# A change to a kernel

A Trainium2 kernel in Tile for eight cores. Each change is traced through the code before it is run; then its result is given, and at the end why.

## The inputs

From the reference program:

~~~python
kernel_name = 'mk_prb_d1_jaxref_r8_b4c78d'
~~~

The reference program's inputs, by name, type and shape, before any split over the cores:

~~~text
L0_attn_x: bfloat16 [1, 1024, 512]
L0_attn_in_proj_w: bfloat16 [18560, 512]
L0_attn_conv_w: bfloat16 [10240, 1, 4]
L0_attn_conv_b: bfloat16 [10240]
L0_attn_dt_bias: bfloat16 [128]
L0_attn_A_log: bfloat16 [128]
L0_attn_D: bfloat16 [128]
L0_attn_norm_w: bfloat16 [8192]
L0_attn_out_proj_w: bfloat16 [512, 8192]
L0_ffn_base_W: bfloat16 [512, 512]
L0_ffn_router_W: bfloat16 [8, 512]
L0_ffn_lora_A: bfloat16 [8, 512, 16]
L0_ffn_lora_B: bfloat16 [8, 16, 512]
~~~

## The kernel

This version passes the check below. Lines that stand in the diff are not repeated here, as marked.

~~~python
from concourse import mybir
import concourse.bass as bass
from concourse.kernels.custom_comms.mesh import tile_mesh_einops_device, tile_mesh_allgather_device
BF = mybir.dt.bfloat16
F32 = mybir.dt.float32
AF = mybir.ActivationFunctionType
OP = mybir.AluOpType
AX = mybir.AxisListType
GRP = [list(range(8))]
# ... lines 10 to 15 stand in the diff
        "L0_attn_dt_bias": (ax,),
        "L0_attn_A_log": (ax,),
        "L0_attn_D": (ax,),
        "L0_attn_norm_w": (ax,),
        "L0_attn_out_proj_w": (None, ax),
        "L0_ffn_base_W": (ax, None),
        "L0_ffn_lora_B": (None, None, ax),
    }
def kernel(tc, ins, outs):
    nc = tc.nc
    out = outs[0]
    x = ins["L0_attn_x"]
    W = ins["L0_attn_in_proj_w"]
    pid = nc.sync.partition_id()
    with (
        tc.sbuf_pool(name="cst", bufs=1) as cst,
        tc.sbuf_pool(name="wk", bufs=2) as wk,
        tc.psum_pool(name="pm", bufs=2) as pm,
        tc.psum_pool(name="pd", bufs=1) as pd,
        tc.tile_pool(name="dr", bufs=1, space=bass.MemoryType.DRAM) as dr,
# ... lines 36 to 51 stand in the diff
        stage = cst.tile([NST, 128], BF, name="stage")
        cb = ins["L0_attn_conv_b"]
        cw = ins["L0_attn_conv_w"]
        cwst = cst.tile([10, 128, 4], BF, name="cwst")
        for (r0, n, off, mul) in ((0, 8, 0, 1024), (8, 1, 8192, 128), (9, 1, 9216, 128)):
            nc.sync.dma_start(out=stage[r0:r0 + n, :], in_=cb[bass.ds(pid * mul + off, n * 128)].rearrange("(a c) -> a c", c=128))
            nc.sync.dma_start(out=cwst[r0:r0 + n, :, :], in_=cw[bass.ds(pid * mul + off, n * 128), 0, :].rearrange("(a c) k -> a c k", c=128))
        nc.sync.dma_start(out=stage[10:18, :], in_=ins["L0_attn_norm_w"][:].rearrange("(a c) -> a c", c=128))
        Dst = cst.tile([8, 2], BF, name="Dst")
        nc.sync.dma_start(out=Dst[:], in_=ins["L0_attn_D"][:].rearrange("(a c) -> a c", c=2))
        alog = cst.tile([128, 16], BF, name="alog")
        dtb = cst.tile([128, 16], BF, name="dtb")
        nc.scalar.dma_start(out=alog[:], in_=ins["L0_attn_A_log"][None, :].to_broadcast([128, 16]))
        nc.scalar.dma_start(out=dtb[:], in_=ins["L0_attn_dt_bias"][None, :].to_broadcast([128, 16]))
        rst = cst.tile([8, 512], BF, name="rst")
        nc.scalar.dma_start(out=rst[:], in_=ins["L0_ffn_router_W"][:, :])
        for k in range(4):
            nc.scalar.dma_start(
                out=WX[:, k, 0:128].rearrange("p (e r) -> p e r", e=8),
                in_=ins["L0_ffn_lora_A"][:, 128 * k:128 * k + 128, :].rearrange("e p r -> p e r"),
            )
        lB = cst.tile([128, 64], BF, name="lB")
        nc.scalar.dma_start(out=lB[:], in_=ins["L0_ffn_lora_B"][:, :, :].rearrange("e r c -> (e r) c"))
        xcol = cst.tile([128, NZ, 64], BF, name="xcol")
        nc.sync.dma_start(out=xcol[:], in_=x[0, :, bass.ds(pid * 64, 64)].rearrange("(z p) c -> p z c", p=128))
        ident = cst.tile([128, 128], BF, name="ident")
        nc.gpsimd.memset(ident[:], 1.0)
        nc.gpsimd.affine_select(out=ident[:], in_=ident[:], pattern=[[-1, 128]], compare_op=OP.is_equal, fill=0.0, base=0, channel_multiplier=1)
        mhalf = cst.tile([128, 2], F32, name="mhalf")
        nc.gpsimd.memset(mhalf[:], -0.5)
        epst = cst.tile([128, 1], F32, name="epst")
        nc.gpsimd.memset(epst[:], EPS)
        tri = cst.tile([128, 128], F32, name="tri")
        nc.gpsimd.memset(tri[:], 1.0)
        nc.gpsimd.affine_select(out=tri[:], in_=tri[:], pattern=[[1, 128]], compare_op=OP.is_ge, fill=0.0, base=0, channel_multiplier=-1)
        trig = cst.tile([128, 128], F32, name="trig")
        nc.gpsimd.memset(trig[:], 1.0)
        nc.gpsimd.affine_select(out=trig[:], in_=trig[:], pattern=[[-1, 128]], compare_op=OP.is_gt, fill=0.0, base=0, channel_multiplier=1)
        ones32 = cst.tile([128, 128], F32, name="ones32")
        nc.gpsimd.memset(ones32[:], 1.0)
        ones1 = cst.tile([128, 1], BF, name="ones1")
        nc.gpsimd.memset(ones1[:], 1.0)
# ... lines 94 to 117 stand in the diff
            s = slice(32 * g, 32 * g + 32)
# ... lines 119 to 127 stand in the diff
                st = wk.tile([128, 6], F32, name="st")
                nc.vector.bn_stats(out=st[:], in_=x_sb[:, 2 * q + j, :])
# ... lines 130 to 211 stand in the diff
            ps = mmps()
            for k in range(4):
# ... lines 214 to 269 stand in the diff
            nc.vector.tensor_reduce(out=km[:], in_=key[:], axis=AX.X, op=OP.max)
# ... lines 271 to 283 stand in the diff
            nc.vector.tensor_tensor(s1[:], s1[:], bc(w1), op=OP.mult)
# ... lines 285 to 412 stand in the diff
~~~

## The check

Each version is built for the chip and then run in the instruction-level simulator with its race detector on. The run must end, and the outputs must be finite and agree with the reference within bounds. A version can fail by a data race, a semaphore race, a deadlock, NaN or inf, wrong values, a read of memory that it has not written, or a refusal by the build. The simulator fills memory that was never written with NaN and refuses most reads of bytes that still belong to an earlier tile. Tile gives a tile its slot at its first write; tiles of one tag take their slots in the order in which the code first writes them, while other ready work may be reordered; a deadlock over slots is found when the kernel is built.

## Change 1, to the kernel above

~~~diff
--- before.py
+++ after.py
@@ -10,6 +10,7 @@
 EPS = 1e-5
 NB, TB = 4, 256
 NZ = 8
+NBIG = 9
 def input_shard_spec():
     ax = ("core_a", "core_b", "hbm")
     return {
@@ -36,16 +37,17 @@
     ):
         def mmps(dtype=F32, n=512):
             return pm.tile([128, n], dtype, tag="mm", name="mm")
-        def osps(dtype=F32, n=512):
-            return pm.tile([128, n], dtype, tag="os", name="os")
+        def big():
+            return wk.tile([128, 2590], BF, tag="big", name="big", bufs=NBIG)
         x_sb = cst.tile([128, NZ, 512], BF, name="x_sb")
         for q in range(4):
             nc.scalar.dma_start(out=x_sb[:, 2 * q:2 * q + 2, :], in_=x[0, 256 * q:256 * q + 256, :].rearrange("(q p) d -> p q d", p=128))
         WT = cst.tile([128, 4, 2304], BF, name="WT")
         WX = cst.tile([128, 4, 224], BF, name="WX")
+        for a, n in ((0, 256), (256, 256), (512, 512)):
+            nc.sync.dma_start_transpose(out=WT[:, :, a:a + n], in_=W[bass.ds(pid * 1024 + (8192 + a), n), :])
         nc.sync.dma_start_transpose(out=WT[:, :, 1024:1152], in_=W[bass.ds(pid * 128 + 16384, 128), :])
         nc.sync.dma_start_transpose(out=WT[:, :, 1152:1280], in_=W[bass.ds(pid * 128 + 17408, 128), :])
-        nc.sync.dma_start_transpose(out=WT[:, :, 0:1024], in_=W[bass.ds(pid * 1024 + 8192, 1024), :])
         nc.sync.dma_start_transpose(out=WX[:, :, 192:208], in_=W[bass.ds(pid * 16 + 18432, 16), :])
         nc.sync.dma_start_transpose(out=WX[:, :, 128:192], in_=ins["L0_ffn_base_W"][:, :])
         NST = 10 + 8
@@ -94,24 +96,6 @@
         pref = cst.tile([128, 8], F32, name="pref")
         for e in range(8):
             nc.gpsimd.memset(pref[:, e:e + 1], float(8 - e))
-        La = cst.tile([128, 2, NZ, 128], BF, name="La")
-        nc.gpsimd.memset(La[0:64], 0.0)
-        nc.gpsimd.memset(La[64:128], 1.0)
-        for lh in range(2):
-            nc.gpsimd.affine_select(out=La[0:64, lh, 0, :], in_=La[0:64, lh, 0, :], pattern=[[-1, 128]], compare_op=OP.is_ge, fill=-3.0e38, base=64 * lh, channel_multiplier=1)
-        nc.gpsimd.tensor_copy(La[0:64, :, 1:NZ, :], La[0:64, :, 0:1, :].to_broadcast([64, 2, NZ - 1, 128]))
-        oh = cst.tile([128, 128], BF, name="oh")
-        nc.gpsimd.tensor_copy(oh[0:64, 0:64], ident[0:64, 0:64])
-        nc.gpsimd.tensor_copy(oh[0:64, 64:128], ident[0:64, 0:64])
-        nc.gpsimd.memset(oh[64:128, :], -1.0)
-        nc.gpsimd.affine_select(out=oh[64:128, 0:16], in_=oh[64:128, 0:16], pattern=[[-3, 16]], compare_op=OP.is_ge, fill=0.0, base=-3, channel_multiplier=1)
-        nc.gpsimd.affine_select(out=oh[64:128, 0:16], in_=oh[64:128, 0:16], pattern=[[3, 16]], compare_op=OP.is_ge, fill=0.0, base=5, channel_multiplier=-1)
-        Ras = []
-        for i in range(3):
-            Ra = cst.tile([128, 16, 128], BF, name=f"Ra{i}")
-            nc.gpsimd.tensor_copy(Ra[0:64], oh[0:64, None, :].to_broadcast([64, 16, 128]))
-            nc.gpsimd.tensor_copy(Ra[64:128], oh[64:128, 0:16, None].to_broadcast([64, 16, 128]))
-            Ras.append(Ra)
         dmod = cst.tile([128, 32], BF, name="dmod")
         nc.gpsimd.memset(dmod[:], 1.0)
         for g in range(4):
@@ -119,9 +103,8 @@
             nc.gpsimd.affine_select(out=dmod[s, :], in_=dmod[s, :], pattern=[[-1, 32]], compare_op=OP.is_equal, fill=0.0, base=0, channel_multiplier=1)
         sel = cst.tile([128, 4, 4, 32], BF, name="sel")
         nc.gpsimd.tensor_copy(sel[:], ident[:].rearrange("p (i r) -> p i r", i=4)[:, :, None, :].to_broadcast([128, 4, 4, 32]))
-        xn = x_sb
         xnT = cst.tile([128, 4, NZ * 128], BF, name="xnT")
-        for q in range(4):
+        def ln_stats(q):
             mv = wk.tile([128, 2, 2], F32, name="mv")
             rs = wk.tile([128, 2], F32, name="rs")
             for j in range(2):
@@ -130,82 +113,99 @@
                 nc.vector.bn_aggr(out=mv[:, j, :], in_=st[:])
             nc.vector.tensor_scalar(rs[:], mv[:, :, 1], EPS, None, op0=OP.add)
             nc.gpsimd.tensor_tensor(rs[:], rs[:], mhalf[:], op=OP.pow)
+            return mv, rs
+        def ln_norm(q, mv, rs):
             for j in range(2):
                 t = 2 * q + j
-                nc.vector.tensor_scalar(xn[:, t, :], x_sb[:, t, :], mv[:, j, 0:1], rs[:, j:j + 1], op0=OP.subtract, op1=OP.mult)
-                nc.sync.dma_start_transpose(out=xnT[:, :, 128 * t:128 * t + 128], in_=xn[:, t, :])
-            if q == 0:
-                nc.sync.dma_start_transpose(out=WT[:, :, 1280:2304], in_=W[bass.ds(pid * 1024, 1024), :])
-        WoT = cst.tile([128, 8, 512], BF, name="WoT")
-        nc.sync.dma_start_transpose(out=WoT[:], in_=ins["L0_attn_out_proj_w"][:, :])
-        pp = osps(BF, 1024)
-        nc.tensor.transpose(out=pp[:, 0:NST], in_=stage[:], identity=ident[:NST, :NST])
-        Dex = cst.tile([8, 2, 64], BF, name="Dex")
-        nc.vector.tensor_copy(Dex[:], Dst[:, :, None].to_broadcast([8, 2, 64]))
-        nc.tensor.transpose(out=pp[:, 18:26], in_=Dex[:].rearrange("p a b -> p (a b)"), identity=ident[:8, :8])
-        for k in range(4):
-            nc.tensor.transpose(out=pp[:, 32 + 10 * k:42 + 10 * k], in_=cwst[:, :, k], identity=ident[:10, :10])
-        for k in range(4):
-            nc.tensor.transpose(out=pp[:, 80 + 8 * k:88 + 8 * k], in_=rst[:, 128 * k:128 * k + 128], identity=ident[:8, :8])
-        par = cst.tile([128, 26], F32, name="par")
-        nc.vector.tensor_copy(par[:], pp[:, 0:26])
-        nc.vector.tensor_copy(WX[:, :, 208:216], pp[:, 80:112].rearrange("p (k e) -> p k e", k=4))
-        cwc = cst.tile([128, 4, 10], BF, name="cwc")
-        nc.vector.tensor_copy(cwc[:], pp[:, 32:72].rearrange("p (k c) -> p k c", k=4))
-        pw = osps()
-        for i in range(4):
-            nc.tensor.matmul(pw[:, 40 * i:40 * i + 40], lhsT=sel[:, i, :, :], rhs=cwc[:], start=True, stop=True)
-        W4 = cst.tile([128, 10, 4], BF, name="W4")
-        for k in range(4):
-            s = slice(32 * k, 32 * k + 32)
-            nc.vector.tensor_copy(W4[s, :, :].rearrange("p c i -> p i c"), pw[s, 0:160].rearrange("p (i k c) -> p i k c", i=4, k=4)[:, :, k, :])
-        CW = cst.tile([128, 40, 32], BF, name="CW")
-        nc.vector.tensor_tensor(CW[:], W4[:].rearrange("p c i -> p (c i)")[:, :, None].to_broadcast([128, 40, 32]), dmod[:, None, :].to_broadcast([128, 40, 32]), op=OP.mult)
-        dgD = cst.tile([128, 8, 128], BF, name="dgD")
-        for ct in range(8):
-            nc.vector.tensor_scalar(dgD[:, ct, :], ident[:], par[:, 18 + ct:19 + ct], None, op0=OP.mult)
-        WoS = WoT
-        u = cst.tile([128, 10, 3 + 1024], BF, name="u")
-        nc.gpsimd.memset(u[:, :, 0:3], 0.0)
+                nc.vector.tensor_scalar(x_sb[:, t, :], x_sb[:, t, :], mv[:, j, 0:1], rs[:, j:j + 1], op0=OP.subtract, op1=OP.mult)
+                pt_ = mmps(BF, 512)
+                for k in range(4):
+                    nc.tensor.transpose(out=pt_[:, 128 * k:128 * k + 128], in_=x_sb[:, t, 128 * k:128 * k + 128], identity=ident[:])
+                nc.scalar.activation(xnT[:, :, 128 * t:128 * t + 128], pt_[:].rearrange("p (k t) -> p k t", k=4), AF.Copy)
+        us = {}
         hsc = {}
         sg = {}
-        def phaseA_u(b):
+        xTs = {}
+        BT = cst.tile([128, NB, 2, 128], BF, name="BT")
+        GRPS = ((0, 4), (4, 4), (8, 2))
+        def pair():
+            return pd.tile([128, 4, TB], F32, tag="df", name="df")
+        def ph_u(b):
             t0 = TB * b
-            for cp in (4, 0, 1, 2, 3):
-                ps = mmps()
-                for j in range(2):
-                    ct = 2 * cp + j
+            u = big()[:].rearrange("p (c t) -> p c t", c=10)
+            us[b] = u
+            if b == 0:
+                nc.gpsimd.memset(u[:, :, 0:3], 0.0)
+            else:
+                nc.gpsimd.tensor_copy(u[:, :, 0:3], us[b - 1][:, :, TB:TB + 3])
+            for c0, n in GRPS:
+                ps = pair()
+                for j in range(n):
+                    ct = c0 + j
                     for k in range(4):
-                        nc.tensor.matmul(ps[:, 256 * j:256 * j + 256], lhsT=WT[:, k, 128 * ct:128 * ct + 128], rhs=xnT[:, k, t0:t0 + TB], start=(k == 0), stop=(k == 3))
-                nc.scalar.activation(u[:, 2 * cp:2 * cp + 2, 3 + t0:3 + t0 + TB], ps[:].rearrange("p (j t) -> p j t", j=2), AF.Copy)
-        def phaseA_conv(b):
+                        nc.tensor.matmul(ps[:, j, :], lhsT=WT[:, k, 128 * ct:128 * ct + 128], rhs=xnT[:, k, t0:t0 + TB], start=(k == 0), stop=(k == 3))
+                nc.scalar.activation(u[:, c0:c0 + n, 3:3 + TB], ps[:, 0:n, :], AF.Copy)
+        stks = {}
+        def ph_stk(b):
+            u = us[b]
+            for i in range(4):
+                st_ = big()
+                sv = st_[:, 0:2560].rearrange("p (c t) -> p c t", c=10)
+                stks[b, i] = sv
+                for k in range(4):
+                    nc.sync.dma_start(out=sv[32 * k:32 * k + 32, :, :], in_=u[32 * i:32 * i + 32, :, k:k + TB])
+        def ph_conv(b):
+            h = wk.tile([128, 10, TB], BF, name="hsc", bufs=4)
+            hsc[b] = h
+            for c0, n in (GRPS[2], GRPS[0], GRPS[1]):
+                ps = pair()
+                for j in range(n):
+                    ct = c0 + j
+                    for i in range(4):
+                        nc.tensor.matmul(ps[32 * i:32 * i + 32, j, :], lhsT=CW[:, 4 * ct + i, :], rhs=stks[b, i][:, ct, :], start=True, stop=True, tile_position=(0, 32 * i))
+                for j in range(n):
+                    ct = c0 + j
+                    nc.scalar.activation(h[:, ct, :], ps[:, j, :], AF.Silu, bias=par[:, ct:ct + 1])
+        def ph_xT(b):
+            h = hsc[b]
+            nc.sync.dma_start_transpose(out=BT[:, b, :, :], in_=h[:, 8, :])
+            xT = big()[:, 0:2048].rearrange("p (c t) -> p c t", c=16)
+            xTs[b] = xT
+            nc.sync.dma_start_transpose(out=xT, in_=h[:, 0:8, :].rearrange("p c t -> p (c t)"))
+        CBs = {}
+        def ph_cb(b):
+            h = hsc[b]
+            for zz in range(2):
+                cs = slice(128 * zz, 128 * zz + 128)
+                pc = mmps()
+                nc.tensor.matmul(pc[:, 0:128], lhsT=h[:, 8, cs], rhs=h[:, 9, cs], start=True, stop=True)
+                cb_ = wk.tile([128, 128], BF, name="CBm", bufs=8)
+                nc.vector.tensor_copy(cb_[:], pc[:, 0:128])
+                CBs[2 * b + zz] = cb_
+        xdts = {}
+        xws = {}
+        def ph_xdt(b):
+            for zz in range(2):
+                z = 2 * b + zz
+                xv = xTs[b].rearrange("p (c z) q -> p c z q", z=2)[:, :, zz, :].rearrange("p c (e q) -> p c e q", e=2)
+                xdt = wk.tile([128, 16, 64], BF, name="xdt", bufs=8)
+                xdts[z] = xdt
+                nc.vector.tensor_tensor(xdt[:].rearrange("p (c e) q -> p c e q", e=2), xv, dt[:, z, :].rearrange("p (c e) -> p c e", e=2)[:, :, :, None].to_broadcast([128, 8, 2, 64]), op=OP.mult)
+                if z < NZ - 1:
+                    xw = wk.tile([128, 16, 64], BF, name="xw", bufs=4)
+                    xws[z] = xw
+                    nc.gpsimd.tensor_tensor(xw[:], xdt[:], ex3[:, 0, z, :, None].to_broadcast([128, 16, 64]), op=OP.mult)
+        def ph_gate(b):
             t0 = TB * b
-            stk = wk.tile([128, 4, 10, TB], BF, name="stk", bufs=1)
-            for i in range(4):
-                for k in range(4):
-                    nc.sync.dma_start(out=stk[32 * k:32 * k + 32, i, :, :], in_=u[32 * i:32 * i + 32, :, t0 + k:t0 + k + TB])
-            h = wk.tile([128, 10, TB], BF, name="hsc")
-            hsc[b] = h
-            for cp in (4, 0, 1, 2, 3):
-                ps = mmps()
-                for j in range(2):
-                    ct = 2 * cp + j
-                    for i in range(4):
-                        nc.tensor.matmul(ps[32 * i:32 * i + 32, 256 * j:256 * j + 256], lhsT=CW[:, 4 * ct + i, :], rhs=stk[:, i, ct, :], start=True, stop=True, tile_position=(0, 32 * i))
-                for j in range(2):
-                    ct = 2 * cp + j
-                    nc.scalar.activation(h[:, ct, :], ps[:, 256 * j:256 * j + 256], AF.Silu, bias=par[:, ct:ct + 1])
-        def phaseA_gate(b):
-            t0 = TB * b
-            g = wk.tile([128, 8, TB], BF, name="sg")
+            g = wk.tile([128, 8, TB], BF, name="sg", bufs=4)
             sg[b] = g
-            for cp in range(4):
-                ps = mmps()
-                for j in range(2):
-                    c0 = 1280 + 128 * (2 * cp + j)
+            for gp in range(2):
+                ps = pair()
+                for j in range(4):
+                    c0 = 1280 + 128 * (4 * gp + j)
                     for k in range(4):
-                        nc.tensor.matmul(ps[:, 256 * j:256 * j + 256], lhsT=WT[:, k, c0:c0 + 128], rhs=xnT[:, k, t0:t0 + TB], start=(k == 0), stop=(k == 3))
-                nc.scalar.activation(g[:, 2 * cp:2 * cp + 2, :], ps[:].rearrange("p (j t) -> p j t", j=2), AF.Silu)
+                        nc.tensor.matmul(ps[:, j, :], lhsT=WT[:, k, c0:c0 + 128], rhs=xnT[:, k, t0:t0 + TB], start=(k == 0), stop=(k == 3))
+                nc.scalar.activation(g[:, 4 * gp:4 * gp + 4, :], ps[:], AF.Silu)
         exs = cst.tile([128, NZ, 24], F32, name="exs")
         exb = cst.tile([128, NZ, 192], BF, name="exb")
         def extras(t):
@@ -214,56 +214,80 @@
                 nc.tensor.matmul(ps[:, 0:216], lhsT=xnT[:, k, 128 * t:128 * t + 128], rhs=WX[:, k, 0:216], start=(k == 0), stop=(k == 3))
             nc.vector.tensor_copy(exs[:, t, :], ps[:, 192:216])
             nc.vector.tensor_copy(exb[:, t, :], ps[:, 0:192])
-        phaseA_u(0)
-        for t in range(NZ):
-            extras(t)
-        def sm(name, dt_=F32, shape=(128, NZ, 16)):
-            return cst.tile(list(shape), dt_, name=name)
-        Aex = cst.tile([128, 16], F32, name="Aex")
-        nc.scalar.activation(Aex[:], alog[:], AF.Exp)
-        v = sm("v")
-        nc.vector.tensor_tensor(v[:], exs[:, :, 0:16], dtb[:, None, :].to_broadcast([128, NZ, 16]), op=OP.add)
-        na = sm("na")
-        nc.vector.scalar_tensor_tensor(na[:], v[:], -1.0, v[:], op0=OP.mult, op1=OP.min)
-        nc.scalar.activation(na[:], na[:], AF.Exp)
-        nc.scalar.activation(na[:], na[:], AF.Ln, bias=1.0)
-        dt = sm("dt")
-        nc.vector.scalar_tensor_tensor(dt[:], v[:], 0.0, na[:], op0=OP.max, op1=OP.add)
-        nc.vector.tensor_scalar(dt[:], dt[:], 100.0, None, op0=OP.min)
-        Adt = sm("Adt")
-        nc.vector.scalar_tensor_tensor(Adt[:], dt[:], -1.0, Aex[:, None, :].to_broadcast([128, NZ, 16]), op0=OP.mult, op1=OP.mult)
-        Adf = Adt[:].rearrange("p z h -> p (z h)")
-        pa = osps()
-        nc.tensor.matmul(pa[:, 0:128], lhsT=Adf, rhs=tri[:], start=True, stop=True)
-        nc.tensor.matmul(pa[:, 128:256], lhsT=tri[:], rhs=Adf, start=True, stop=True)
-        nc.tensor.matmul(pa[:, 256:384], lhsT=trig[:], rhs=Adf, start=True, stop=True)
-        nc.tensor.matmul(pa[:, 384:512], lhsT=ones32[:], rhs=Adf, start=True, stop=True)
-        a32 = cst.tile([128, 128], F32, name="a32")
-        nc.vector.tensor_copy(a32[:], pa[:, 0:128])
-        ex3 = cst.tile([128, 3, NZ, 16], F32, name="ex3")
-        nc.scalar.activation(ex3[:].rearrange("p a z h -> p (a z h)"), pa[:, 128:512], AF.Exp)
-        P3 = cst.tile([128, 3, 128], BF, name="P3")
-        r1 = cst.tile([128, 128], F32, name="r1")
-        hi_of = lambda t_: t_[:].bitcast(BF).rearrange("p (l two) -> p l two", two=2)[:, :, 1]
-        nc.vector.tensor_copy(P3[:, 0, :], hi_of(a32))
-        nc.vector.tensor_tensor(r1[:], a32[:], P3[:, 0, :], op=OP.subtract)
-        nc.vector.tensor_copy(P3[:, 1, :], hi_of(r1))
-        nc.vector.tensor_tensor(P3[:, 2, :], r1[:], P3[:, 1, :], op=OP.subtract)
-        dp = dr.tile([128, 3, 128], BF, name="dp")
-        nc.sync.dma_start(out=dp[:], in_=P3[:])
-        dpv = dp[:].rearrange("(z h) q l -> (h q) z l", z=NZ)
-        dpw = dp[:].rearrange("(z h) q l -> z q h l", z=NZ)
-        for lh in range(2):
-            nc.sync.dma_start(out=La[67:115, lh, :, :], in_=dpv)
-        def router():
+        with tc.manual_schedule():
+            m0 = ln_stats(0)
+            m1 = ln_stats(1)
+            ln_norm(0, *m0)
+            ln_norm(1, *m1)
+            m2 = ln_stats(2)
+            m3 = ln_stats(3)
+            ph_u(0)
+            ln_norm(2, *m2)
+            ln_norm(3, *m3)
+            pr = mmps(BF, 512)
+            for k in range(4):
+                nc.tensor.transpose(out=pr[:, 8 * k:8 * k + 8], in_=rst[:, 128 * k:128 * k + 128], identity=ident[:8, :8])
+            nc.vector.tensor_copy(WX[:, :, 208:216], pr[:, 0:32].rearrange("p (k e) -> p k e", k=4))
+            for t in range(NZ):
+                extras(t)
+            nc.sync.dma_start_transpose(out=WT[:, :, 1280:2304], in_=W[bass.ds(pid * 1024, 1024), :])
+            ph_stk(0)
+            pp = mmps(BF, 1024)
+            nc.tensor.transpose(out=pp[:, 0:NST], in_=stage[:], identity=ident[:NST, :NST])
+            Dex = cst.tile([8, 2, 64], BF, name="Dex")
+            nc.vector.tensor_copy(Dex[:], Dst[:, :, None].to_broadcast([8, 2, 64]))
+            nc.tensor.transpose(out=pp[:, 18:26], in_=Dex[:].rearrange("p a b -> p (a b)"), identity=ident[:8, :8])
+            for k in range(4):
+                nc.tensor.transpose(out=pp[:, 32 + 10 * k:42 + 10 * k], in_=cwst[:, :, k], identity=ident[:10, :10])
+            par = cst.tile([128, 26], F32, name="par")
+            nc.vector.tensor_copy(par[:], pp[:, 0:26])
+            cwc = cst.tile([128, 4, 10], BF, name="cwc")
+            nc.vector.tensor_copy(cwc[:], pp[:, 32:72].rearrange("p (k c) -> p k c", k=4))
+            pw = mmps()
+            for i in range(4):
+                nc.tensor.matmul(pw[:, 40 * i:40 * i + 40], lhsT=sel[:, i, :, :], rhs=cwc[:], start=True, stop=True)
+            W4 = cst.tile([128, 10, 4], BF, name="W4")
+            for k in range(4):
+                s = slice(32 * k, 32 * k + 32)
+                nc.vector.tensor_copy(W4[s, :, :].rearrange("p c i -> p i c"), pw[s, 0:160].rearrange("p (i k c) -> p i k c", i=4, k=4)[:, :, k, :])
+            CW = cst.tile([128, 40, 32], BF, name="CW")
+            nc.vector.tensor_tensor(CW[:], W4[:].rearrange("p c i -> p (c i)")[:, :, None].to_broadcast([128, 40, 32]), dmod[:, None, :].to_broadcast([128, 40, 32]), op=OP.mult)
+            dgD = cst.tile([128, 8, 128], BF, name="dgD")
+            for ct in range(8):
+                nc.vector.tensor_scalar(dgD[:, ct, :], ident[:], par[:, 18 + ct:19 + ct], None, op0=OP.mult)
+            La = cst.tile([128, 2, NZ, 128], BF, name="La")
+            nc.gpsimd.memset(La[0:64], 0.0)
+            nc.gpsimd.memset(La[64:128], 1.0)
+            for lh in range(2):
+                nc.gpsimd.affine_select(out=La[0:64, lh, 0, :], in_=La[0:64, lh, 0, :], pattern=[[-1, 128]], compare_op=OP.is_ge, fill=-3.0e38, base=64 * lh, channel_multiplier=1)
+            nc.gpsimd.tensor_copy(La[0:64, :, 1:NZ, :], La[0:64, :, 0:1, :].to_broadcast([64, 2, NZ - 1, 128]))
+            oh = cst.tile([128, 128], BF, name="oh")
+            nc.gpsimd.tensor_copy(oh[0:64, 0:64], ident[0:64, 0:64])
+            nc.gpsimd.tensor_copy(oh[0:64, 64:128], ident[0:64, 0:64])
+            nc.gpsimd.memset(oh[64:128, :], -1.0)
+            nc.gpsimd.affine_select(out=oh[64:128, 0:16], in_=oh[64:128, 0:16], pattern=[[-3, 16]], compare_op=OP.is_ge, fill=0.0, base=-3, channel_multiplier=1)
+            nc.gpsimd.affine_select(out=oh[64:128, 0:16], in_=oh[64:128, 0:16], pattern=[[3, 16]], compare_op=OP.is_ge, fill=0.0, base=5, channel_multiplier=-1)
+            Ras = []
+            for i in range(3):
+                Ra = cst.tile([128, 16, 128], BF, name=f"Ra{i}")
+                nc.gpsimd.tensor_copy(Ra[0:64], oh[0:64, None, :].to_broadcast([64, 16, 128]))
+                nc.gpsimd.tensor_copy(Ra[64:128], oh[64:128, 0:16, None].to_broadcast([64, 16, 128]))
+                Ras.append(Ra)
+            def sm(name, dt_=F32, shape=(128, NZ, 16)):
+                return cst.tile(list(shape), dt_, name=name)
             lg = exs[:, :, 16:24]
             shp = [128, NZ, 8]
             def rt(name, s=shp):
                 return cst.tile(list(s), F32, name=name)
             m1 = rt("m1", (128, NZ)); m2 = rt("m2", (128, NZ)); km = rt("km", (128, NZ))
             key = rt("key"); s1 = rt("s1"); s2 = rt("s2"); l2 = rt("l2")
+            e21 = rt("e21", (128, NZ)); w1 = rt("w1", (128, NZ)); w2 = rt("w2", (128, NZ))
             bc = lambda t_: t_[:, :, None].to_broadcast(shp)
             prb = pref[:, None, :].to_broadcast(shp)
+            v = sm("v")
+            nc.vector.tensor_tensor(v[:], exs[:, :, 0:16], dtb[:, None, :].to_broadcast([128, NZ, 16]), op=OP.add)
+            na = sm("na")
+            nc.vector.scalar_tensor_tensor(na[:], v[:], -1.0, v[:], op0=OP.mult, op1=OP.min)
             nc.vector.tensor_reduce(out=m1[:], in_=lg, axis=AX.X, op=OP.max)
             nc.vector.tensor_tensor(key[:], lg, bc(m1), op=OP.is_equal)
             nc.vector.tensor_tensor(key[:], key[:], prb, op=OP.mult)
@@ -271,13 +295,53 @@
             nc.vector.tensor_tensor(s1[:], key[:], bc(km), op=OP.is_equal)
             nc.vector.scalar_tensor_tensor(l2[:], s1[:], -3.0e38, lg, op0=OP.mult, op1=OP.add)
             nc.vector.tensor_reduce(out=m2[:], in_=l2[:], axis=AX.X, op=OP.max)
+            nc.vector.tensor_tensor(e21[:], m2[:], m1[:], op=OP.subtract)
+            Aex = cst.tile([128, 16], F32, name="Aex")
+            nc.scalar.activation(Aex[:], alog[:], AF.Exp)
+            nc.scalar.activation(na[:], na[:], AF.Exp)
+            nc.scalar.activation(e21[:], e21[:], AF.Exp)
+            nc.scalar.activation(na[:], na[:], AF.Ln, bias=1.0)
+            dt = sm("dt")
+            nc.vector.scalar_tensor_tensor(dt[:], v[:], 0.0, na[:], op0=OP.max, op1=OP.add)
+            nc.vector.tensor_scalar(dt[:], dt[:], 100.0, None, op0=OP.min)
+            Adt = sm("Adt")
+            nc.vector.scalar_tensor_tensor(Adt[:], dt[:], -1.0, Aex[:, None, :].to_broadcast([128, NZ, 16]), op0=OP.mult, op1=OP.mult)
+            Adf = Adt[:].rearrange("p z h -> p (z h)")
+            ph_u(1)
+            ph_stk(1)
+            pa = mmps()
+            nc.tensor.matmul(pa[:, 0:128], lhsT=Adf, rhs=tri[:], start=True, stop=True)
+            nc.tensor.matmul(pa[:, 128:256], lhsT=trig[:], rhs=Adf, start=True, stop=True)
+            nc.tensor.matmul(pa[:, 256:384], lhsT=ones32[:], rhs=Adf, start=True, stop=True)
+            a32 = cst.tile([128, 128], F32, name="a32")
+            nc.vector.tensor_copy(a32[:], pa[:, 0:128])
+            ex3 = cst.tile([128, 2, NZ, 16], F32, name="ex3")
+            nc.scalar.activation(ex3[:].rearrange("p a z h -> p (a z h)"), pa[:, 128:384], AF.Exp)
+            eA = cst.tile([128, 128], BF, name="eA")
+            nc.scalar.activation(eA[:], pa[:, 0:128], AF.Exp)
+            P3 = cst.tile([128, 3, 128], BF, name="P3")
+            r1 = cst.tile([128, 128], F32, name="r1")
+            hi_of = lambda t_: t_[:].bitcast(BF).rearrange("p (l two) -> p l two", two=2)[:, :, 1]
+            nc.vector.tensor_copy(P3[:, 0, :], hi_of(a32))
+            nc.vector.tensor_tensor(r1[:], a32[:], P3[:, 0, :], op=OP.subtract)
+            nc.vector.tensor_copy(P3[:, 1, :], hi_of(r1))
+            nc.vector.tensor_tensor(P3[:, 2, :], r1[:], P3[:, 1, :], op=OP.subtract)
+            dp = dr.tile([128, 3, 128], BF, name="dp")
+            dpe = dr.tile([128, 128], BF, name="dpe")
+            nc.sync.dma_start(out=dp[:], in_=P3[:])
+            nc.sync.dma_start(out=dpe[:], in_=eA[:])
+            dpv = dp[:].rearrange("(z h) q l -> (h q) z l", z=NZ)
+            dpw = dp[:].rearrange("(z h) q l -> z q h l", z=NZ)
+            for lh in range(2):
+                nc.sync.dma_start(out=La[67:115, lh, :, :], in_=dpv)
+            def ra_load(z):
+                nc.sync.dma_start(out=Ras[z % 3][64:67, :, :], in_=dpw[z])
+            for z in range(3):
+                ra_load(z)
             nc.vector.tensor_tensor(key[:], l2[:], bc(m2), op=OP.is_equal)
             nc.vector.tensor_tensor(key[:], key[:], prb, op=OP.mult)
             nc.vector.tensor_reduce(out=km[:], in_=key[:], axis=AX.X, op=OP.max)
             nc.vector.tensor_tensor(s2[:], key[:], bc(km), op=OP.is_equal)
-            e21 = rt("e21", (128, NZ)); w1 = rt("w1", (128, NZ)); w2 = rt("w2", (128, NZ))
-            nc.vector.tensor_tensor(e21[:], m2[:], m1[:], op=OP.subtract)
-            nc.scalar.activation(e21[:], e21[:], AF.Exp)
             nc.vector.tensor_scalar(w1[:], e21[:], 1.0, None, op0=OP.add)
             nc.vector.reciprocal(w1[:], w1[:])
             nc.vector.tensor_tensor(w2[:], e21[:], w1[:], op=OP.mult)
@@ -285,128 +349,167 @@
             nc.vector.tensor_tensor(s2[:], s2[:], bc(w2), op=OP.mult)
             nc.vector.tensor_tensor(s1[:], s1[:], s2[:], op=OP.add)
             nc.vector.tensor_scalar(s1[:], s1[:], 2.0, None, op0=OP.mult)
-            midw = cst.tile([128, NZ, 128], BF, name="midw")
+            midw = big()[:, 0:1024].rearrange("p (z t) -> p z t", z=NZ)
             for z in range(NZ):
                 nc.gpsimd.tensor_tensor(midw[:, z, :].rearrange("p (e r) -> p e r", e=8), exb[:, z, 0:128].rearrange("p (e r) -> p e r", e=8), s1[:, z, :, None].to_broadcast([128, 8, 16]), op=OP.mult)
-            pt_ = osps(BF, 1024)
+            ph_gate(0)
+            WoS = x_sb
+            nc.sync.dma_start_transpose(out=WoS[:], in_=ins["L0_attn_out_proj_w"][:, :])
+            ph_conv(0)
+            pt_ = mmps(BF, 1024)
             for z in range(NZ):
                 nc.tensor.transpose(out=pt_[:, 128 * z:128 * z + 128], in_=midw[:, z, :], identity=ident[:])
-            midT = cst.tile([128, NZ * 128], BF, name="midT")
-            nc.scalar.activation(midT[:], pt_[:], AF.Copy)
-            pi = osps()
+            midT = big()
+            nc.vector.tensor_copy(midT[:, 0:1024], pt_[:])
+            ph_xT(0)
+            ph_u(2)
+            ph_stk(2)
+            ph_cb(0)
+            ph_xdt(0)
+            pi = mmps()
             for z in range(NZ):
                 nc.tensor.matmul(pi[:, 64 * z:64 * z + 64], lhsT=midT[:, 128 * z:128 * z + 128], rhs=lB[:], start=True, stop=True)
             ffx = cst.tile([128, NZ, 64], F32, name="ffx")
             nc.vector.tensor_tensor(ffx[:], pi[:].rearrange("p (z c) -> p z c", z=NZ), exb[:, :, 128:192], op=OP.add)
             nc.gpsimd.tensor_tensor(ffx[:], ffx[:], xcol[:], op=OP.add)
-            return ffx
-        phaseA_conv(0)
-        phaseA_gate(0)
-        Es = {}
-        def exps(z):
-            E = wk.tile([128, 16, 128], BF, name="E", bufs=3)
-            Es[z] = E
-            Ra = Ras[z % 3]
-            nc.sync.dma_start(out=Ra[64:67, :, :], in_=dpw[z])
-            for hg in range(2):
-                df = pd.tile([128, 2, 512], F32, name="df")
-                for lh in range(2):
-                    nc.tensor.matmul(df[:, lh, :], lhsT=La[0:115, lh, z, :], rhs=Ra[0:115, 8 * hg:8 * hg + 8, 64 * lh:64 * lh + 64], start=True, stop=True)
-                nc.scalar.activation(E[:, 8 * hg:8 * hg + 8, :].rearrange("p h (a l) -> p a h l", a=2), df[:].rearrange("p a (h l) -> p a h l", h=8), AF.Exp)
-        state = {"S": None}
-        pts = {}
-        def phaseB(z):
-            b, zz = divmod(z, 2)
-            cs = slice(128 * zz, 128 * zz + 128)
-            h = hsc[b]
-            pc = osps()
-            nc.tensor.matmul(pc[:, 0:128], lhsT=h[:, 8, cs], rhs=h[:, 9, cs], start=True, stop=True)
-            CBm = wk.tile([128, 128], BF, name="CBm")
-            nc.vector.tensor_copy(CBm[:], pc[:, 0:128])
-            M = wk.tile([128, 16, 128], BF, name="M")
-            nc.vector.tensor_tensor(M[:], Es[z][:], CBm[:, None, :].to_broadcast([128, 16, 128]), op=OP.mult)
-            ptx = osps(BF, 1024)
             for ct in range(8):
-                nc.tensor.transpose(out=ptx[:, 128 * ct:128 * ct + 128], in_=h[:, ct, cs], identity=ident[:])
-            xdt = wk.tile([128, 16, 64], BF, name="xdt")
-            nc.vector.tensor_tensor(xdt[:], ptx[:].rearrange("p (h q) -> p h q", h=16), dt[:, z, :, None].to_broadcast([128, 16, 64]), op=OP.mult)
-            offs = None
-            S = state["S"]
-            if z > 0:
-                offs = wk.tile([128, 16, 64], BF, name="offs")
+                nc.vector.tensor_scalar(WoS[:, ct, :], WoS[:, ct, :], par[:, 10 + ct:11 + ct], None, op0=OP.mult)
+            ph_gate(1)
+            ph_conv(1)
+            ph_xT(1)
+            ph_u(3)
+            ph_stk(3)
+            ph_cb(1)
+            ph_xdt(1)
+            ph_gate(2)
+            ph_conv(2)
+            ph_xT(2)
+            ph_gate(3)
+            ph_cb(2)
+            ph_xdt(2)
+            ph_conv(3)
+            ph_xT(3)
+            ph_cb(3)
+            ph_xdt(3)
+            WTf = WT[:].rearrange("p k c -> p (k c)")
+            Es = {}
+            Ms = {}
+            Css = {}
+            pts = {}
+            rgs = {}
+            ys = {}
+            g2s = {}
+            st8 = {"S": None, "Sd": None}
+            def eab(z):
+                return WTf[:, 2048 * (z % 2):2048 * (z % 2) + 2048]
+            def eab_load(z):
+                nc.sync.dma_start(out=eab(z), in_=dpe[16 * z:16 * z + 16, :].rearrange("h l -> (h l)")[None, :].to_broadcast([128, 2048]))
+            def exps(z):
+                E = big()
+                Ev = E[:, 0:2048].rearrange("p (h l) -> p h l", h=16)
+                Es[z] = Ev
+                Ra = Ras[z % 3]
+                for hg in range(2):
+                    df = pair()
+                    dv = df[:].rearrange("p (a b) t -> p a (b t)", a=2)
+                    for lh in range(2):
+                        nc.tensor.matmul(dv[:, lh, :], lhsT=La[0:115, lh, z, :], rhs=Ra[0:115, 8 * hg:8 * hg + 8, 64 * lh:64 * lh + 64], start=True, stop=True)
+                    nc.scalar.activation(Ev[:, 8 * hg:8 * hg + 8, :].rearrange("p h (a l) -> p a h l", a=2), dv.rearrange("p a (h l) -> p a h l", h=8), AF.Exp)
+                if z + 3 < NZ:
+                    ra_load(z + 3)
+            def mk(z):
+                b, zz = divmod(z, 2)
+                M = big()
+                Mv = M[:, 0:2048].rearrange("p (h l) -> p h l", h=16)
+                Ms[z] = Mv
+                nc.vector.tensor_tensor(Mv, Es[z], CBs[z][:, None, :].to_broadcast([128, 16, 128]), op=OP.mult)
+                if z > 0:
+                    Cs = WTf[:, 4096 + 2048 * (z % 2):6144 + 2048 * (z % 2)].rearrange("p (h l) -> p h l", h=16)
+                    Css[z] = Cs
+                    nc.vector.tensor_tensor(Cs, eab(z).rearrange("p (h l) -> p h l", h=16), hsc[b][:, 9, 128 * zz:128 * zz + 128][:, None, :].to_broadcast([128, 16, 128]), op=OP.mult)
+            def ymm(z):
+                b, zz = divmod(z, 2)
+                cs = slice(128 * zz, 128 * zz + 128)
+                h = hsc[b]
+                pys = [pm.tile([128, 4, 128], F32, tag="y", name="py") for _ in range(2)]
+                for ct in range(8):
+                    py = pys[ct // 4]
+                    nc.tensor.matmul(py[:, ct % 4, :], lhsT=dgD[:, ct, :], rhs=h[:, ct, cs], start=(ct % 4 == 0), stop=False, skip_group_check=True)
+                for ct in range(8):
+                    py = pys[ct // 4]
+                    for e in range(2):
+                        hd = 2 * ct + e
+                        nc.tensor.matmul(py[64 * e:64 * e + 64, ct % 4, :], lhsT=xdts[z][:, hd, :], rhs=Ms[z][:, hd, :], start=False, stop=(z == 0 and ct % 4 == 3), tile_position=(0, 64 * e), skip_group_check=True)
+                if z > 0:
+                    S = st8["S"]
+                    for ct in range(8):
+                        py = pys[ct // 4]
+                        for e in range(2):
+                            hd = 2 * ct + e
+                            nc.tensor.matmul(py[64 * e:64 * e + 64, ct % 4, :], lhsT=S[:, hd, :], rhs=Css[z][:, hd, :], start=False, stop=(ct % 4 == 3), tile_position=(0, 64 * e), skip_group_check=True)
+                y = wk.tile([128, 8, 128], BF, name="y")
+                ys[z] = y
                 for hf in range(2):
-                    po = osps()
-                    nc.tensor.matmul(po[:], lhsT=h[:, 9, cs], rhs=S[:, 8 * hf:8 * hf + 8, :], start=True, stop=True)
-                    nc.vector.tensor_tensor(offs[:, 8 * hf:8 * hf + 8, :], po[:].rearrange("p (h q) -> p h q", h=8), ex3[:, 0, z, 8 * hf:8 * hf + 8, None].to_broadcast([128, 8, 64]), op=OP.mult)
-            y = wk.tile([128, 8, 128], BF, name="y")
-            g2 = wk.tile([128, 8, 128], BF, name="g2")
-            for hf in range(2):
-                py = pm.tile([128, 4, 128], F32, tag="y", name="py")
-                for c in range(4):
-                    ct = 4 * hf + c
-                    nc.tensor.matmul(py[:, c, :], lhsT=dgD[:, ct, :], rhs=h[:, ct, cs], start=(c == 0), stop=False, skip_group_check=True)
-                if offs is not None:
-                    for c in range(4):
-                        ct = 4 * hf + c
-                        nc.tensor.matmul(py[:, c, :], lhsT=offs[:, 2 * ct:2 * ct + 2, :], rhs=ident[:], start=False, stop=False, skip_group_check=True)
-                for c in range(4):
-                    for e in range(2):
-                        hd = 2 * (4 * hf + c) + e
-                        nc.tensor.matmul(py[64 * e:64 * e + 64, c, :], lhsT=xdt[:, hd, :], rhs=M[:, hd, :], start=False, stop=(c == 3), tile_position=(0, 64 * e), skip_group_check=True)
-                nc.vector.tensor_tensor(y[:, 4 * hf:4 * hf + 4, :], py[:], sg[b][:, 4 * hf:4 * hf + 4, cs], op=OP.mult)
-            nc.gpsimd.tensor_tensor(g2[:], y[:], y[:], op=OP.mult)
-            if z < NZ - 1:
-                xw = wk.tile([128, 16, 64], BF, name="xw")
-                nc.gpsimd.tensor_tensor(xw[:], xdt[:], ex3[:, 1, z, :, None].to_broadcast([128, 16, 64]), op=OP.mult)
-                pb = osps(BF, 1024)
-                nc.tensor.transpose(out=pb[:, 0:128], in_=h[:, 8, cs], identity=ident[:])
-                BT = wk.tile([128, 128], BF, name="BT")
-                nc.vector.tensor_copy(BT[:], pb[:, 0:128])
+                    nc.vector.tensor_tensor(y[:, 4 * hf:4 * hf + 4, :], pys[hf][:], sg[b][:, 4 * hf:4 * hf + 4, cs], op=OP.mult)
+                g2 = wk.tile([128, 8, 128], BF, name="g2", bufs=1)
+                g2s[z] = g2
+                nc.scalar.activation(g2[:], y[:], AF.Square)
+            def states(z):
+                b, zz = divmod(z, 2)
                 Sn = wk.tile([128, 16, 64], BF, name="S")
-                if S is not None:
-                    Sd = wk.tile([128, 16, 64], BF, name="Sd")
-                    nc.gpsimd.tensor_tensor(Sd[:], S[:], ex3[:, 2, z, :, None].to_broadcast([128, 16, 64]), op=OP.mult)
                 for hf in range(2):
-                    pst = osps()
-                    nc.tensor.matmul(pst[:], lhsT=BT[:], rhs=xw[:, 8 * hf:8 * hf + 8, :], start=True, stop=True)
+                    pst = mmps()
+                    nc.tensor.matmul(pst[:], lhsT=BT[:, b, zz, :], rhs=xws[z][:, 8 * hf:8 * hf + 8, :], start=True, stop=True)
                     o = Sn[:, 8 * hf:8 * hf + 8, :]
                     pv = pst[:].rearrange("p (h q) -> p h q", h=8)
-                    if S is None:
+                    if z == 0:
                         nc.vector.tensor_copy(o, pv)
                     else:
-                        nc.vector.tensor_tensor(o, pv, Sd[:, 8 * hf:8 * hf + 8, :], op=OP.add)
-                state["S"] = Sn
-            pq = osps()
-            for ct in range(8):
-                nc.tensor.matmul(pq[:, 0:1], lhsT=g2[:, ct, :], rhs=ones1[:], start=(ct == 0), stop=(ct == 7))
-            rg = wk.tile([128, 1], F32, name="rg")
-            nc.vector.tensor_scalar(rg[:], pq[:, 0:1], 1.0 / 1024, EPS, op0=OP.mult, op1=OP.add)
-            nc.gpsimd.tensor_tensor(rg[:], rg[:], mhalf[:, 0:1], op=OP.pow)
-            po = mmps()
-            for ct in range(8):
-                nc.tensor.matmul(po[:], lhsT=y[:, ct, :], rhs=WoS[:, ct, :], start=(ct == 0), stop=(ct == 7))
-            if zz == 0:
-                pts[b] = wk.tile([128, 8, 2, 64], BF, name="pt")
-            nc.scalar.activation(pts[b][:, :, zz, :], po[:].rearrange("p (s f) -> p s f", s=8), AF.Copy, scale=rg[:, 0:1])
-        for ct in range(8):
-            nc.vector.tensor_scalar(WoS[:, ct, :], WoT[:, ct, :], par[:, 10 + ct:11 + ct], None, op0=OP.mult)
-        ffx = None
-        for b in range(NB):
-            if b + 1 < NB:
-                phaseA_u(b + 1)
-            exps(2 * b)
-            exps(2 * b + 1)
-            phaseB(2 * b)
-            if b == 0:
-                ffx = router()
-            if b + 1 < NB:
-                phaseA_conv(b + 1)
-                phaseA_gate(b + 1)
-            phaseB(2 * b + 1)
-            rsd = cst.tile([128, 128], BF, name=f"rsd{b}")
-            tile_mesh_einops_device(tc, rsd[:], pts[b][:].rearrange("p s z f -> p (s z f)"), reduce="R p (S f) -> S p f", op=OP.add, replica_groups=GRP)
-            fin = cst.tile([128, 2, 64], BF, name=f"fin{b}")
-            nc.vector.tensor_tensor(fin[:], rsd[:].rearrange("p (z f) -> p z f", z=2), ffx[:, 2 * b:2 * b + 2, :], op=OP.add)
-            og = wk.tile([128, 2, 512], BF, name="og")
-            tile_mesh_allgather_device(tc, og[:], fin[:], "R p z f -> S p z (R f)", replica_groups=GRP)
-            nc.sync.dma_start(out=out[0, TB * b:TB * b + TB, :].rearrange("(z p) d -> p z d", p=128), in_=og[:])
+                        nc.vector.tensor_tensor(o, pv, st8["Sd"][:, 8 * hf:8 * hf + 8, :], op=OP.add)
+                st8["S"] = Sn
+                if z + 1 < NZ - 1:
+                    Sd = wk.tile([128, 16, 64], BF, name="Sd", bufs=1)
+                    nc.gpsimd.tensor_tensor(Sd[:], Sn[:], ex3[:, 1, z + 1, :, None].to_broadcast([128, 16, 64]), op=OP.mult)
+                    st8["Sd"] = Sd
+            def outp(z):
+                b, zz = divmod(z, 2)
+                pq = mmps()
+                for ct in range(8):
+                    nc.tensor.matmul(pq[:, 0:1], lhsT=g2s[z][:, ct, :], rhs=ones1[:], start=(ct == 0), stop=(ct == 7))
+                rg = wk.tile([128, 1], F32, name="rg")
+                nc.vector.tensor_scalar(rg[:], pq[:, 0:1], 1.0 / 1024, EPS, op0=OP.mult, op1=OP.add)
+                nc.gpsimd.tensor_tensor(rg[:], rg[:], mhalf[:, 0:1], op=OP.pow)
+                po = mmps()
+                for ct in range(8):
+                    nc.tensor.matmul(po[:], lhsT=ys[z][:, ct, :], rhs=WoS[:, ct, :], start=(ct == 0), stop=(ct == 7))
+                if zz == 0:
+                    pts[b] = wk.tile([128, 8, 2, 64], BF, name="pt")
+                nc.scalar.activation(pts[b][:, :, zz, :], po[:].rearrange("p (s f) -> p s f", s=8), AF.Copy, scale=rg[:, 0:1])
+                if zz == 1:
+                    reduce(b)
+            def reduce(b):
+                rsd = wk.tile([128, 128], BF, name="rsd")
+                tile_mesh_einops_device(tc, rsd[:], pts[b][:].rearrange("p s z f -> p (s z f)"), reduce="R p (S f) -> S p f", op=OP.add, replica_groups=GRP)
+                fin = wk.tile([128, 2, 64], BF, name="fin")
+                nc.vector.tensor_tensor(fin[:], rsd[:].rearrange("p (z f) -> p z f", z=2), ffx[:, 2 * b:2 * b + 2, :], op=OP.add)
+                og = wk.tile([128, 2, 512], BF, name="og")
+                tile_mesh_allgather_device(tc, og[:], fin[:], "R p z f -> S p z (R f)", replica_groups=GRP)
+                nc.sync.dma_start(out=out[0, TB * b:TB * b + TB, :].rearrange("(z p) d -> p z d", p=128), in_=og[:])
+            exps(0)
+            eab_load(1)
+            mk(0)
+            exps(1)
+            eab_load(2)
+            for z in range(NZ):
+                if z + 2 < NZ:
+                    exps(z + 2)
+                if z + 1 < NZ:
+                    mk(z + 1)
+                ymm(z)
+                if z < NZ - 1:
+                    states(z)
+                if z + 3 < NZ:
+                    eab_load(z + 3)
+                if z > 0:
+                    outp(z - 1)
+            outp(NZ - 1)
~~~

### Trace

1. Hunks in diff order.
- `NBIG = 9` is added. `osps` goes, and `big()` gives wk tiles [128, 2590] BF, tag "big", 9 slots.
- The `WT[:, :, 0:1024]` transpose is split into 256 + 256 + 512.
- `La`, `oh` and `Ras` move later.
- LN is split into `ln_stats` and `ln_norm`; xnT now comes from PE transposes through tag "mm".
- Phase functions `ph_u`, `ph_stk`, `ph_conv`, `ph_xT`, `ph_cb`, `ph_xdt` and `ph_gate` replace phaseA. New wk tags are CBm (8), xdt (8), xw (4), hsc (4) and sg (4). PSUM pairs use tag "df".
- `with tc.manual_schedule():` encloses everything after `extras`.
- Router work is interleaved; `midw`, `midT` and xT live in "big".
- `eA` and `dpe` go through DRAM and are broadcast into WT as `WTf`. `WoS = x_sb`.
- The last part is `exps`, `mk`, `ymm`, `states`, `outp` and `reduce`, with a loop over z = 0..7.

2. PSUM. Tag "mm" has 2 slots of one bank, "y" has 2 of one bank, and "df" is 4*256*4 = 4096 B, two banks, with bufs=1. That is 6 of 8 banks. Each `ps[:, j, :]` is 1024 B, so no matmul output crosses a bank. Closed.

3. SBUF. Is there room? The cst tiles, padded to 32 B, add to about 79,328 B. The wk tiles: big 9*5184 = 46,656; hsc 20,480; CBm 2,048; xdt 16,384; xw 8,192; sg 16,384; y 4,096; g2 2,048; S 4,096; Sd 2,048; pt 4,096; og 4,096; rsd, fin and the small ones about 1,280. That is 131,904. The sum is 211,232 B. The Trainium skill's SBUF page gives about 208 KiB usable, about 212,800 B, so it fits by about 1,600 B. Scratch inside the mesh helpers is not printed, so this stays open but is not shown to fail.

4. Tile "u". Block b needs columns b*256-3 onward. `u[:, :, 0:3]` is memset for b=0 and copied from `us[b - 1][:, :, TB:TB + 3]` otherwise. `ph_stk` reads `k:k + TB`, at most column 258 of 259. Every byte is written first. Closed.

5. `xT`. h[:, 0:8, :] flattens to 2048 columns, hence 16 blocks of 128 with c' = 2*ct + zz. `rearrange("p (c z) q -> p c z q", z=2)` picks zz, giving eight 128-wide groups split into two heads of 64. That matches `dt` split as (c e). Closed.

6. Reuse of WT. `eab` uses flat columns 0..4095, and `Css` uses 4096..8191, of 9216. All u and gate matmuls that read WT precede the first `eab_load(1)` in the code, and Tile orders the write after those reads. `eab(z)` for z+3 shares a parity with z+1, whose read is `mk(z + 1)`, earlier in the same trip. Closed.

7. Decay terms. The former index 0 of ex3, exp of the inclusive sum, is now `eA`, carried to `Cs` = C * exp. Indices 0 and 1 of the new `ex3` come from `trig` and `ones32`; `xw` uses 0 and `Sd` uses 1. For chunk 1, `Sd` is made from Sn(0) with `ex3[:, 1, 1]`. That is consistent with the old formula.

8. Tag "big" slots. Tiles in order: u0, s0 x4, u1, s1 x4, midw, midT, xT0, u2, s2 x4, and so on. u0 is free once `ph_stk(0)` and the halo copy are done, so the tenth tile, s1_3, takes its slot. At `midw`, s0 x4, u1 and s1 x4 hold all nine. The first release is `ph_conv(0)`, which the code writes after midw. If only whole-program order were allowed, this would already stick.

9. Suppose instead that each engine keeps its own order. midw's writes sit on GpSimd. `ph_conv(0)` on PE needs CW and s0 and nothing from GpSimd after midw. PE reaches it through `ph_u(1)`, `pa` and `ph_gate(0)`, so midw proceeds. Likewise s2_2 on the sync queue waits for midT (`pi`) and xT0 (`xdt`), and s3_3 waits for xT1; neither waiter blocks its releaser. With engine order this tag closes.

10. Tag "xw", `bufs=4`. `ph_xdt` writes xw for `z < NZ - 1`: z=0,1 in `ph_xdt(0)`, 2,3 in `(1)`, 4,5 in `(2)`, 6 in `(3)`. Seven tiles are written on GpSimd before the main loop. The only reader is `states(z)`, `rhs=xws[z][...]`, inside the loop. So xw4 waits for states(0), xw5 for states(1) and xw6 for states(2). Can GpSimd be released each time?

11. First waits. xw4: PE goes on through conv(3), cb(3), the exps and ymm(0), none of which needs later GpSimd work, to states(0). Its pst tiles are evacuated by `tensor_copy` since z == 0. xw4 runs. xw5: ymm(1) uses S(0), and states(1) issues both pst matmuls into the two "mm" slots. These read xw1 and finish, so xw5 runs.

12. Third wait. xw6 needs the states(2) matmuls on PE. Before them PE has outp(0), whose `pq = mmps()` needs an "mm" slot. Both slots hold the states(1) pst tiles until `nc.vector.tensor_tensor(o, pv, st8["Sd"]...)`. That needs Sd(1), written by `nc.gpsimd.tensor_tensor(Sd[:], Sn[:], ...)` in states(0), which is behind xw6 in GpSimd's program. Independently, ymm(2), before states(2), has `lhsT=S[:, hd, :]` with S = S(1), needing the same add.

13. The cycle: xw6 (GpSimd) waits for states(2) (PE); that waits for ymm(2) and S(1) (VectorE); that waits for Sd(1) (GpSimd), queued after xw6. Could reordering break it? Sd has its own tag and is ready after Sn(0), so a free scheduler could lift Sd(1) ahead of xw6. The block, however, is under `tc.manual_schedule()`, whose name says the written order is kept. The Trainium skill's PSUM page states that the GpSimd queue is strict FIFO, so the chip cannot lift it either. The helper's definition is not printed; only free reordering would save this.

14. Remaining places. hsc, sg, CBm and xdt have as many slots as tiles (4, 4, 8, 8). `Sd` with bufs=1 is read by states(z) before its next write. `ra_load(z + 3)` follows exps(z), which read the same Ra. Nothing here fails earlier.

15. Weighing. Whole-program order sticks at midw over "big"; per-engine order sticks at xw6, a closed cycle over four "xw" slots. Either reading of a kept order gives a slot deadlock, found at build. Only reordering inside the manual block lets it through, with the tight SBUF total as a lesser risk. The forecast is a deadlock.

Verdict before the run: it deadlocks (chance of passing: 22 in 100).

### Result

The version deadlocked.

~~~text
concourse.bass_interp.DeadlockException: Deadlock detected!
Tile mm_1374 (needed by I-1375, InstMatmult from kernel.py::478) is waiting for a slot of tag 'mm' (without tag= or offset=, a tile's tag is its name) of pool 'pm' (bufs=2); all of that tag's slots are held by mm_1365, mm_1368.
Tile g2_1362 (needed by I-1363, InstActivation from kernel.py::456) is waiting for a slot of tag 'g2' (without tag= or offset=, a tile's tag is its name) of pool 'wk' (bufs=1); all of that tag's slots are held by g2_1292.
Tile xw_1222 (needed by I-1223, InstTensorTensor from kernel.py::197) is waiting for a slot of tag 'xw' (without tag= or offset=, a tile's tag is its name) of pool 'wk' (bufs=4); all of that tag's slots are held by xw_1002, xw_1006, xw_1149, xw_1153.
If the tiles on a line above must be live at the same time, raise bufs= for their tag or give some of them another tag.
Core 0, ins I-1302, InstTensorTensor from kernel.py::472 deadlocked waiting for instruction I-1223, InstTensorTensor from kernel.py::197 to start in instruction I-1302
Core 0, ins I-1367, InstTensorTensor from kernel.py::468 deadlocked waiting for instruction I-1302, InstTensorTensor from kernel.py::472 to complete in instruction I-1367
Core 0, ins I-1370, InstTensorTensor from kernel.py::468 deadlocked waiting for instruction I-1302, InstTensorTensor from kernel.py::472 to complete in instruction I-1370
Core 0, ins I-1370, InstTensorTensor from kernel.py::468 deadlocked waiting for instruction I-1367, InstTensorTensor from kernel.py::468 to start in instruction I-1370
Core 0, ins I-1372, InstTensorTensor from kernel.py::472 deadlocked waiting for instruction I-1367, InstTensorTensor from kernel.py::468 to complete in instruction I-1372
Core 0, ins I-1372, InstTensorTensor from kernel.py::472 deadlocked waiting for instruction I-1370, InstTensorTensor from kernel.py::468 to complete in instruction I-1372
[cut]
~~~

## Trying a fix

Steps 10 to 13 found this fault. xw_1222 finds all four "xw" slots held; Sd's I-1302 waits for I-1223 to start, and the adds I-1367 and I-1370 wait for I-1302. A repair must issue late xw writes after their releasing states; three more slots would exceed step 3's margin of about 1,600 B.

~~~diff
--- before.py
+++ after.py
@@ -185,4 +185,8 @@
         xdts = {}
         xws = {}
+        def ph_xw(z):
+            xw = wk.tile([128, 16, 64], BF, name="xw", bufs=4)
+            xws[z] = xw
+            nc.gpsimd.tensor_tensor(xw[:], xdts[z][:], ex3[:, 0, z, :, None].to_broadcast([128, 16, 64]), op=OP.mult)
         def ph_xdt(b):
             for zz in range(2):
@@ -192,8 +196,6 @@
                 xdts[z] = xdt
                 nc.vector.tensor_tensor(xdt[:].rearrange("p (c e) q -> p c e q", e=2), xv, dt[:, z, :].rearrange("p (c e) -> p c e", e=2)[:, :, :, None].to_broadcast([128, 8, 2, 64]), op=OP.mult)
-                if z < NZ - 1:
-                    xw = wk.tile([128, 16, 64], BF, name="xw", bufs=4)
-                    xws[z] = xw
-                    nc.gpsimd.tensor_tensor(xw[:], xdt[:], ex3[:, 0, z, :, None].to_broadcast([128, 16, 64]), op=OP.mult)
+                if z < 4:
+                    ph_xw(z)
         def ph_gate(b):
             t0 = TB * b
@@ -509,4 +511,6 @@
                 if z < NZ - 1:
                     states(z)
+                if z + 4 < NZ - 1:
+                    ph_xw(z + 4)
                 if z + 3 < NZ:
                     eab_load(z + 3)
~~~

GpSimd now issues Sd(z + 1) before xw(z + 4), whose slot states(z) has already released in written order. Four slots then serve all seven tiles, with no added SBUF. The g2 and mm waits should clear once the Sd(1) add can run. Each xdt tile has its own slot until the late read. The remaining risk is a fault further on, in later slots or around the mesh helpers, which the deadlock hid; a pass is more likely than not. Chance of passing: 77 in 100.

The patched version passed the check.

The run confirms that moving the late xw writes ends the deadlock; it was not run on a chip. The patch cures the fault with four slots, and gives up writing chunks 4 to 6 of xw ahead of the loop. "A repair must issue late xw writes after their releasing states" is too strong: by step 11 xw4 and xw5 could start where they stood, so of the xw writes xw6 alone was in the cycle.

## Why change 1 failed

The rule, from the message, is that under a manual schedule a tile waits for a slot of its tag while later work on its engine waits for it to start. If the work that frees the slot depends on that later work, neither can run. Before the change, each trip of `phaseB` that wrote an xw read it in its own pst matmuls, so no xw waited for a later chunk's state.

On a chip. The build stops while the instructions are being ordered, so no program exists and nothing reaches a chip.

The trace in hindsight. Steps 10 to 13 decided it.

Step 9 is false where it says "s2_2 on the sync queue waits for midT (`pi`) and xT0 (`xdt`)". Nine slots give midw, midT, xT0 and u2 the four of s0, and s2_0 that of midw. Then s2_1 needs one release, s2_2 a second and s2_3 a third, so s2_2 does not need both.

Step 13 rested on the name `manual_schedule()`; the message's wait for the blocked xw product to start settles that doubt. No "big" tile is listed as waiting, so step 8's midw stall under whole-program order did not occur, and the patched version, which leaves that tag as it was, passed. Step 1 is false where it calls CBm, xdt, xw, hsc and sg new wk tags: the lines that the diff removes already had them in wk, and only their slot counts are new.

To carry over. When a change writes a tag's tiles ahead of the code that reads them under a manual schedule, count them against `bufs`, and check whether freeing a slot needs work queued behind the blocked write on the same engine.
